# A change to a kernel

A Trainium2 kernel in raw Bass. Each change is traced through the code before it is run; then its result is given, and at the end why.

## The inputs

From the reference program:

~~~python
kernel_name = 'mk_adaln_d1_jaxref_r8_d2fa8e'
~~~

The reference program's inputs, by name, type and shape:

~~~text
L0_attn_x: float32 [2, 512, 256]
L0_attn_w_qkv: float32 [256, 768]
L0_attn_w_o: float32 [256, 256]
L0_attn_dw1: float32 [256, 1, 4, 128]
L0_attn_qkw: float32 [1, 4, 128, 4, 16]
L0_attn_dd_w: float32 [256, 1, 64]
L0_ffn_router_w: float32 [256, 8]
L0_ffn_gate_w: float32 [8, 256, 256]
L0_ffn_up_w: float32 [8, 256, 256]
L0_ffn_down_w: float32 [8, 256, 256]
L0_ffn_shared_gate_w: float32 [256, 256]
L0_ffn_shared_up_w: float32 [256, 256]
L0_ffn_shared_down_w: float32 [256, 256]
L0_c: float32 [2, 256]
L0_wmod: float32 [256, 1536]
~~~

## The kernel

This version passes the check below. Parts that the changes do not touch are left out, as marked.

~~~python
import concourse.bass as bass
from concourse import mybir
from contextlib import ExitStack, contextmanager
P = 128
F32 = mybir.dt.float32
BF16 = mybir.dt.bfloat16
ALU = mybir.AluOpType
ACT = mybir.ActivationFunctionType
AX = mybir.AxisListType
MASKED = 1e30
class Done:
    def __init__(self, sem):
        self.sem, self.base, self.n = sem, 0, 0
    def mark(self, ins, by=1):
        ins.then_inc(self.sem, by)
        self.n += by
        return self.base + self.n
    def now(self):
        return self.base + self.n
    def enter(self, var, per):
        saved = (self.base, self.n)
        self.base, self.n = self.base + self.n + var * per, 0
# ... lines 23 to 25 left out
        self.base, self.n = saved[0], saved[1] + times * per
def adaln_layer(nc, x, w_qkv, w_oT, dw1, qkw, dd_w, router_w, gate_w, up_w, down_w,
                shared_gate, shared_up, shared_down, cT, wmod, slots_in, slots_out, out):
    BT, D = x.shape
    B = cT.shape[1]
    T = BT // B
    NT = BT // P
    TI = T // P
    KT = D // P
    C, _, M4 = qkw.shape
    N = M4 // 4
    HD = D // N
    R = 2
    G = N // 4
# ... lines 40 to 43 left out
    QSCALE = -float(HD) ** -0.5
    LN_EPS, RMS_EPS = 1e-5, 1e-6
    TRI = [P * (t * (t + 1) // 2) for t in range(TI + 1)]
    TRK = [P * (TI * s - s * (s - 1) // 2) for s in range(TI + 1)]
    assert D == 256 and N == 16 and C == 4 and TI == 4 and F == D and E == 8
    assert NSLOT * P >= BT + E * (P - 1) and NSLOT % 4 == 0
    with ExitStack() as ctx:
        def sb(name, shape, dt=F32):
            return ctx.enter_context(nc.sbuf_tensor(name, shape, dt))
        def sem(name):
            return ctx.enter_context(nc.semaphore(name))
        bank = [ctx.enter_context(nc.psum_tensor(f"bank{i}", [P, 512], F32)) for i in range(8)]
        xs = sb("xs", [P, NT, D])
# ... lines 57 to 63 stand in the diff
        mean_var = sb("mean_var", [P, NT, 2])
        nw = sb("nw", [P, 3, 64])
        rstd = sb("rstd", [P, NT])
        rrms = sb("rrms", [P, 64])
        early = sb("early", [P, KT * 3 * D + KT * C * P])
# ... lines 69 to 72 left out
        woT_s = sb("woT_s", [P, KT, D])
# ... lines 74 to 76 left out
        DD = sb("DD", [P, NT, 64])
# ... lines 78 to 87 left out
        QW = part(R * KT, T)
# ... lines 89 to 92 left out
        HQ = sb("HQ", [P, R, TRI[TI]])
        HK = sb("HK", [P, R, TRK[TI]])
        Hp = early[:, :].rearrange("p (r n) -> p r n", r=R)
        O = sb("O", [P, TI, D])
        VK = sb("VK", [P, TI, N, 2, HD])
        QCg = sb("QCg", [P, T])
        KCg = sb("KCg", [P, T])
        Wq2 = sb("Wq2", [P, TI, R, 4])
        Wk2 = sb("Wk2", [P, TI, R, 4])
        DG = sb("DG", [P, 2, TI, R, 2, P])
        late4 = sb("late4", [P, 4096])
        Hk = late4[:, 0:R * TRK[TI]].rearrange("p (r n) -> p r n", r=R)
        VW = DG[:, 0, :, :, :, :].rearrange("p s r j c -> p s r (j c)")
        X = sb("X", [P, 4, T])
        Xf = X[:, :, :].rearrange("p a n -> p (a n)")
        XH = [Xf[:, 0:TRI[TI]], late4[:, R * TRK[TI]:R * TRK[TI] + TRI[TI]]]
        Y = sb("Y", [P, 2, T])
        YT = [Y[:, 1, 2 * P:3 * P], Y[:, 1, 0:2 * P], Xf[:, TRI[TI]:TRI[TI] + 3 * P], Y[:, 0, :]]
        hT = sb("hT", [P, 2, KT, P])
        ZT = [Y[:, 1, 3 * P:4 * P], late4[:, R * TRK[TI] + TRI[TI]:], Xf[:, TRI[TI] + 3 * P:TRI[TI] + 6 * P],
              hT[:, :, :, :].rearrange("p a k t -> p (a k t)")]
        PT = sb("PT", [P, 2, T])
        rowmin = sb("rowmin", [P, 4])
        rowsum = sb("rowsum", [P, 4])
        rsum = sb("rsum", [P, 4])
# ... lines 118 to 124 stand in the diff
        gh = late[:, 1024:2048].rearrange("p (a c t) -> p a c t", a=2, c=C)
        wmod_s = [QC[:, :, :].rearrange("p a b -> p (a b)")[:, 0:6 * D],
                  KC[:, :, :].rearrange("p a b -> p (a b)")[:, 0:6 * D]]
        stackv = late4
        stack = [stackv[:, 512 * i:512 * i + 512] for i in range(5)]
# ... lines 130 to 137 left out
        slot_y = PT[:, :, :].rearrange("p a (b d) -> p (a b) d", d=D)
        slot_xT = O[:, 0:2, :].rearrange("p s (k t) -> p s k t", k=KT)
# ... lines 140 to 145 left out
        before = sb("before", [P, P])
# ... lines 147 to 155 left out
        d_x, d_c, d_wm, d_w, d_out = (sem(n) for n in ("d_x", "d_c", "d_wm", "d_w", "d_out"))
        d_zero, d_gu, d_shared, d_scatter = sem("d_zero"), sem("d_gu"), sem("d_shared"), sem("d_scatter")
        d_slot = [sem(f"d_slot{i}") for i in range(RING)]
        d_y = [sem(f"d_y{i}") for i in range(RING)]
        d_back = [sem(f"d_back{i}") for i in range(NT)]
        dve_done, pool_done = sem("dve_done"), sem("pool_done")
        dve_step, pe_step, pool_step = sem("dve_step"), sem("pe_step"), sem("pool_step")
        pool_ready, ones_ready = sem("pool_ready"), sem("ones_ready")
        c_exp, c_ready, mod_mm, mod_copied = (sem(n) for n in ("c_exp", "c_ready", "mod_mm", "mod_copied"))
        var_ready, root_ready = sem("var_ready"), sem("root_ready")
        h_ready, hT_mm, hT_ready = sem("h_ready"), sem("hT_mm"), sem("hT_ready")
        dwh_mm, g_sq, g_arg, g_tanh, g_ready = (sem(n) for n in ("dwh_mm", "g_sq", "g_arg", "g_tanh", "g_ready"))
        proj_mm, proj_copied = sem("proj_mm"), sem("proj_copied")
# ... lines 169 to 176 stand in the diff
        hp_mm, hp_ready, hv_mm = sem("hp_mm"), sem("hp_ready"), sem("hv_mm")
        o_ready, oT_mm, oT_ready, ao_mm, x1_ready = (sem(n) for n in ("o_ready", "oT_mm", "oT_ready", "ao_mm", "x1_ready"))
        h2_ready, h2_mm, h2_T, r_mm, r_max = (sem(n) for n in ("h2_ready", "h2_mm", "h2_T", "r_mm", "r_max"))
        half_ready, one_ready, rank_mm, rows_scaled, route_ready, slot_known = (
            sem(n) for n in ("half_ready", "one_ready", "rank_mm", "rows_scaled", "route_ready", "slot_known"))
        xT_mm, xT_ready, y_ready, zeros_ready = sem("xT_mm"), sem("xT_ready"), sem("y_ready"), sem("zeros_ready")
        gu_mm, th_ready, hm_ready, hmT_mm, hmT_ready, dn_mm, dn_read, out_ready = (
            sem(n) for n in ("gu_mm", "th_ready", "hm_ready", "hmT_mm", "hmT_ready", "dn_mm", "dn_read", "out_ready"))
        C_LOGIT, C_PT, C_HP, C_ONE, C_E, C_X1 = 16, 8, 8, 1, 2, 1
        STEPS = 4 * TI
        T_LAG = 6
# ... lines 188 to 190 left out
        def counted(done, loop, times, per):
            with loop as var:
                saved = done.enter(var, per)
                yield var
                done.leave(saved, times, per)
        def run_groups(fori, step, lag):
            for k in range(lag):
                step(0, k, False)
            with fori(0, G - 1) as g:
                for k in range(lag, STEPS + lag):
                    step(g, k, False)
            for k in range(lag, STEPS + lag):
                step(G - 1, k, True)
        def bc(ap, axis, n):
            a = ap.unsqueeze(axis)
            shape = list(a.shape)
            shape[axis] = n
            return a.broadcast_to(shape)
# ... lines 209 to 213 left out
        def expert_weights(base, e=None):
# ... lines 215 to 233 left out
        def _(sp):
# ... lines 235 to 243 left out
            sp.dma_start(woT_s[:, :, :], w_oT.rearrange("(k p) n -> p k n", p=P)).then_inc(d_w, 16)
            sp.dma_start(rw_s[:, :, :], router_w.rearrange("(k p) n -> p k n", p=P)).then_inc(d_w, 16)
            sp.wait_ge(zeros_ready, 1)
            sp.dma_start(slots_in.rearrange("(a p) d -> p a d", p=P), bc(zeros, 1, NSLOT)).then_inc(d_zero, 16)
# ... lines 248 to 256 left out
            sp.wait_ge(pair_ready, B * G * 2 * TI + C_ONE)
            load_expert(shared_s, shared_gate, shared_up, shared_down, d_shared)
            for r in range(RING):
                sp.sem_inc(d_y[r], 16)
            with sp.Fori(0, NSLOT // RING) as i:
                for r in range(RING):
                    sp.wait_ge(y_ready, i * RING + (r + 1))
                    sp.dma_start(slots_out[bass.ds(i * (RING * P) + r * P, P), :], slot_y[:, r, :]).then_inc(d_y[r], 16)
            for t in range(NT):
                sp.wait_ge(out_ready, t + 1)
                sp.dma_start(out[P * t:P * (t + 1), :], xs[:, t, :]).then_inc(d_out, 16)
            sp.wait_ge(d_out, 16 * NT)
        @block.gpsimd
# ... lines 270 to 276 stand in the diff
                pool.affine_select(out=m[:, :], in_=m[:, :], compare_op=ALU.not_equal, fill=1.0,
                                   base=0, pattern=[[-1, P]], channel_multiplier=1)
            pool.affine_select(out=mask_b[:, :], in_=mask_b[:, :], compare_op=ALU.is_ge, fill=MASKED,
                               base=0, pattern=[[-1, P]], channel_multiplier=1)
# ... lines 281 to 295 left out
            pool.sem_inc(pair_ready, C_ONE)
            pool.sem_inc(vw_ready, C_ONE)
            pool.wait_ge(d_zero, 16)
            with pool.Fori(0, B) as b:
                pool.wait_ge(stack_act, (b + 1) * 3 * TI)
                pool.wait_ge(stack_dve, (b + 1) * 2 * TI)
                def prepare(g, p, s, after=None):
# ... lines 303 to 305 left out
                    else:
                        pool.wait_ge(term_ready, after)
                    if s == 0:
                        pool.wait_ge(logit_read, (b * G + g) * STEPS + (8 * p + 8 - STEPS + C_LOGIT))
                    pool.sem_inc(pool_step, 1)
# ... lines 311 to 315 left out
                    if s == 0:
                        pool.sem_inc(pool_step, 1)
# ... lines 318 to 329 left out
                pool.wait_ge(x1_ready, b * TI + C_X1)
                pool.sem_inc(pool_step, 1)
                pool.memset(Hk[:, :, :], 0.0)
                pool.memset(Hp[:, :, :], 0.0).then_inc(sums_clear, 1)
                def step(g, k, last):
                    def term(k):
                        t, m = at(k)
                        y = YT[t][:, 0:P * (t + 1)]
                        pool.wait_ge(prod_ready, (b * G + g) * STEPS + (k + 1))
                        pool.sem_inc(pool_step, 1)
                        pool.tensor_tensor(y, y, ZT[t][:, 0:P * (t + 1)], ALU.add).then_inc(term_ready, 1)
# ... lines 341 to 352 left out
                pool.wait_ge(logit_read, (b + 1) * G * STEPS - 8 + C_LOGIT)
# ... lines 354 to 366 left out
            with pool.Fori(0, NSLOT // RING - 1) as i:
                for r in range(RING):
                    pool.wait_ge(xT_mm, i * RING + (r + 1))
                    pool.dma_start(slot_x[:, r, :], slots_in[bass.ds(i * (RING * P) + (RING + r) * P, P), :]).then_inc(d_slot[r], 16)
            for r in range(RING):
                pool.wait_ge(d_y[r], 16 * (NSLOT // RING + 1))
            for t in range(NT):
                pool.indirect_dma_start(out=back[:, t, :], out_offset=None, in_=slots_out[:, :],
                                        in_offset=bass.IndirectOffsetOnAxis(ap=row_of[:, t:t + 1], axis=0)).then_inc(d_back[t], 16)
        @block.scalar
        def _(act):
            act.sem_inc(pt_ready, C_E)
            act.sem_inc(hmT_ready, C_E)
            act.sem_inc(xT_ready, C_E)
            act.sem_inc(proj_copied, C_E)
            act.wait_ge(d_c, 16)
            act.activation(c_e[:, 0, :], c_s[:, :], ACT.Exp, scale=-1.0).then_inc(c_exp, 1)
            for i in range(3 * B):
                act.wait_ge(mod_mm, i + 1)
                act.activation(mod[:, i // 3, 512 * (i % 3):512 * (i % 3) + 512], bank[i][:, :], ACT.Copy).then_inc(mod_copied, 1)
# ... lines 387 to 390 left out
            with act.Fori(0, B) as b:
                for t in range(TI):
                    tile, p = b * TI + t, t % 2
                    bk = bank[4 * p:4 * p + 4]
                    act.wait_ge(hT_mm, tile + 1)
                    act.activation(hT[:, p, :, :], bk[0][:, 0:D].rearrange("p (k t) -> p k t", k=KT), ACT.Copy).then_inc(hT_ready, 1)
                    act.wait_ge(dwh_mm, tile + 1)
                    act.activation(gl[:, p, :], bk[2][:, :], ACT.Square).then_inc(g_sq, 1)
# ... lines 399 to 405 left out
                    act.activation(W[:, tile, :], bk[3][:, 0:D], ACT.Copy, scale=0.5).then_inc(proj_copied, 1)
            root(1, 64)
            with act.Fori(0, B) as b:
                for t in range(TI):
                    tile = b * TI + t
                    act.wait_ge(stack_mm, tile * 5 + 1)
                    act.activation(QC[:, :, P * t:P * (t + 1)], bank[0][:, :].rearrange("p (a t) -> p a t", t=P), ACT.Copy).then_inc(stack_act, 1)
                    act.wait_ge(stack_mm, tile * 5 + 3)
                    act.activation(KC[:, :, P * t:P * (t + 1)], bank[2][:, :].rearrange("p (a t) -> p a t", t=P), ACT.Copy).then_inc(stack_act, 1)
                    act.wait_ge(stack_mm, tile * 5 + 5)
                    act.activation(QT[:, :, P * t:P * (t + 1)], bank[4][:, 0:2 * P].rearrange("p (a t) -> p a t", t=P), ACT.Copy)
                    act.activation(KTr[:, :, P * t:P * (t + 1)], bank[4][:, 2 * P:4 * P].rearrange("p (a t) -> p a t", t=P), ACT.Copy).then_inc(stack_act, 1)
                for t in range(TI):
                    for r in range(R):
                        n = 4 * t + 2 * r
                        act.wait_ge(hh_mm, b * 16 + (n + 1))
                        act.activation(HQ[:, r, TRI[t]:TRI[t + 1]], bank[n % 8][:, 0:P * (t + 1)], ACT.Copy).then_inc(hq_copied, 1)
                act.wait_ge(hq_copied, (b + 1) * 8)
                def step(g, k, last):
                    base = (b * G + g) * STEPS
                    def product(k):
                        t, m = at(k)
                        if k % 8 == 0:
                            act.wait_ge(w2_ready, (b * G + g) * 2 + (k // 8 + 1))
                        act.wait_ge(logit_read, base + (k - 3 + C_LOGIT))
                        act.activation(YT[t][:, 0:P * (t + 1)], HQ[:, 0, TRI[t]:TRI[t + 1]], ACT.Copy, scale=Wq2[:, t, 0, m:m + 1])
                        act.activation(ZT[t][:, 0:P * (t + 1)], HQ[:, 1, TRI[t]:TRI[t + 1]], ACT.Copy,
                                       scale=Wq2[:, t, 1, m:m + 1]).then_inc(prod_ready, 1)
                    def exponential(k):
                        t, m = at(k)
                        x = XH[m % 2][:, TRI[t]:TRI[t + 1]]
                        act.wait_ge(logit_read, base + (k + 1 + C_LOGIT))
                        act.activation(x, x, ACT.Exp, bias=rowmin[:, t:t + 1], scale=-1.0,
                                       accum_out=rowsum[:, t:t + 1]).then_inc(exp_done, 1)
                    def diagonal(k):
                        t, m = at(k)
                        act.wait_ge(rsum_ready, base + (k + 1))
                        act.activation(RD[:, m % 2 * TI + t, :], ident[:, :], ACT.Copy, scale=rsum[:, t:t + 1]).then_inc(rd_ready, 1)
                    def transposed(k):
                        s, m = at(k)
# ... lines 446 to 452 stand in the diff
                    if k >= 1 and (k - 1 < STEPS or not last):
                        diagonal(k - 1)
                    if k + 2 < STEPS or not last:
                        product(k + 2)
                    if k < STEPS or not last:
                        exponential(k)
# ... lines 459 to 470 stand in the diff
                act.activation(x2T[:, :, P * t:P * (t + 1)], bank[t % 2][:, 0:D].rearrange("p (k t) -> p k t", k=KT), ACT.Copy).then_inc(h2_T, 1)
            act.wait_ge(r_max, 1)
            act.activation(rbest[:, :], rbest[:, :], ACT.Tanh, scale=0.5).then_inc(half_ready, 1)
            def step(i, j, last):
                def slot_transposed(j):
                    act.wait_ge(xT_mm, i * RING + (j + 1))
                    act.wait_ge(gu_mm, i * RING + (NT + j - 1))
                    act.activation(slot_xT[:, j % 2, :, :], bank[6 + j % 2][:, 0:D].rearrange("p (k t) -> p k t", k=KT), ACT.Copy).then_inc(xT_ready, 1)
                def tanh(j):
                    act.wait_ge(gu_mm, i * RING + (NT + j + 1))
                    act.wait_ge(hm_ready, i * RING + (NT + j - 1 + C_E))
                    act.activation(Y[:, j % 2, 0:F], bank[j % 2][:, 0:F], ACT.Tanh, scale=0.5).then_inc(th_ready, 1)
                def hidden_transposed(j):
                    act.wait_ge(hmT_mm, i * RING + (NT + j + 1 + C_E))
                    act.wait_ge(dn_mm, i * RING + (NT + j - 1 + C_E))
                    act.activation(hT[:, j % 2, :, :], bank[2 + j % 2][:, 0:F].rearrange("p (k t) -> p k t", k=KT), ACT.Copy).then_inc(hmT_ready, 1)
                if j >= 0 and there(j, last):
                    slot_transposed(j)
                if there(j - 2, last):
                    hidden_transposed(j - 2)
                if there(j - 1, last):
                    tanh(j - 1)
            run_experts(act.Fori, step)
        @block.vector
        def _(dve):
            done = Done(dve_done)
            def wait(v):
                dve.wait_ge(dve_done, v)
# ... lines 499 to 504 stand in the diff
            dve.memset(ones[:, :], 1.0).then_inc(ones_ready, 1)
            dve.wait_ge(ones_ready, 1)
            dve.wait_ge(c_exp, 1)
            wait(done.mark(dve.tensor_scalar(c_e[:, 1, :], c_e[:, 0, :], 1.0, None, ALU.add)))
            wait(done.mark(dve.reciprocal(c_e[:, 2, :], c_e[:, 1, :])))
            wait(done.mark(dve.tensor_tensor(c_e[:, 0, :], c_e[:, 2, :], c_s[:, :], ALU.mult)))
            for i in range(KT * B):
                ins = dve.tensor_scalar(c_rows[i], ones[:, :], c_e[:, 0, i:i + 1], None, ALU.mult)
            ins.then_inc(c_ready, 1)
            def layernorm_stats():
# ... lines 515 to 520 left out
                dve.tensor_scalar(nw[:, 0, 0:NT], mean_var[:, :, 1], LN_EPS, None, ALU.add).then_inc(var_ready, 1)
            def rsqrt(i, n, r):
                dve.wait_ge(root_ready, i + 1)
                wait(done.mark(dve.reciprocal(r, nw[:, 1, 0:n])))
                wait(done.mark(dve.tensor_tensor(nw[:, 2, 0:n], r, r, ALU.mult)))
                wait(done.mark(dve.tensor_tensor(nw[:, 2, 0:n], nw[:, 2, 0:n], nw[:, 0, 0:n], ALU.mult)))
                wait(done.mark(dve.tensor_scalar(nw[:, 2, 0:n], nw[:, 2, 0:n], -0.5, 1.5, ALU.mult, ALU.add)))
                wait(done.mark(dve.tensor_tensor(r, r, nw[:, 2, 0:n], ALU.mult)))
# ... lines 529 to 534 left out
            for o in (2, 5):
# ... lines 536 to 540 left out
                wait(done.mark(dve.scalar_tensor_tensor(low, gate, -0.25, low, ALU.min, ALU.mult)))
                wait(done.mark(dve.tensor_tensor(gate, up, low, ALU.add)))
            def modulated(dst, tile, b, scale, shift):
                wait(done.mark(dve.tensor_scalar(dst, xs[:, tile, :], mean_var[:, tile, 0:1], rstd[:, bass.ds(tile, 1)], ALU.subtract, ALU.mult)))
                wait(done.mark(dve.tensor_tensor(dst, dst, mod[:, b, scale * D:(scale + 1) * D], ALU.mult)))
                return dve.tensor_tensor(dst, dst, mod[:, b, shift * D:(shift + 1) * D], ALU.add)
            PER = 3 * TI
            with dve.Fori(0, B) as b:
                saved = done.enter(b, PER)
                modulated(h[:, 0, :], b * TI, b, 1, 0).then_inc(h_ready, 1)
                for t in range(TI):
# ... lines 552 to 556 left out
                    wait(done.mark(dve.tensor_scalar(gl[:, p, :], gl[:, p, :], 0.044715, 1.0, ALU.mult, ALU.add)))
                    dve.tensor_tensor(gl[:, p, :], pre[:, :], gl[:, p, :], ALU.mult).then_inc(g_arg, 1)
                    dve.wait_ge(g_tanh, tile + 1)
                    dve.scalar_tensor_tensor(gh[:, p, :, :].rearrange("p c t -> p (c t)"), gl[:, p, :], 1.0, pre[:, :], ALU.add, ALU.mult).then_inc(g_ready, 1)
                done.leave(saved, B, PER)
            dve.wait_ge(proj_copied, NT + C_E)
            w1 = W[:, :, :].rearrange("p t (c i n) -> p (t c) (i n)", c=C, i=4)[:, :, 0:2 * N]
            wait(done.mark(dve.tensor_tensor(sq.rearrange("p (a b) -> p a b", b=2 * N), w1, w1, ALU.mult)))
            wait(done.mark(dve.tensor_reduce(nw[:, 0, :], sq.rearrange("p (a b) -> p a b", b=N), AX.X, ALU.add)))
            dve.tensor_scalar(nw[:, 0, :], nw[:, 0, :], 1.0 / N, RMS_EPS, ALU.mult, ALU.add).then_inc(var_ready, 1)
            rsqrt(1, 64, rrms[:, :])
            w1 = W[:, :, :].rearrange("p t (c i n) -> p (t c) i n", c=C, i=4)[:, :, 0:2, :]
            done.mark(dve.tensor_tensor(w1, w1, bc(rrms[:, :].rearrange("p (a i) -> p a i", i=2), 3, N), ALU.mult))
            for o in (0, 2 * N):
# ... lines 571 to 577 stand in the diff
                    tile = b * TI + t
                    w = weights_of(tile)
                    q3 = QK[:, tile, 0:D].rearrange("p (n h) -> p n h", n=N)
                    k3 = QK[:, tile, D:2 * D].rearrange("p (n h) -> p n h", n=N)
                    qc = stack[0].rearrange("p (n u h) -> p n u h", n=N, u=2)
                    kc = stack[2].rearrange("p (n u h) -> p n u h", n=N, u=2)
# ... lines 584 to 586 left out
                    dve.tensor_tensor(qc[:, :, 0, :], q3, bc(DD[:, tile, 0:N], 2, HD), ALU.mult)
                    dve.tensor_copy(qc[:, :, 1, :], q3).then_inc(stack_ready, 1)
                    for r in range(R):
                        ins = dve.tensor_tensor(stack[1][:, r * D:(r + 1) * D].rearrange("p (n h) -> p n h", n=N), q3, bc(w[:, 0, r, :], 2, HD), ALU.mult)
                    ins.then_inc(stack_ready, 1)
                    dve.tensor_copy(kc[:, :, 0, :], k3)
                    dve.tensor_tensor(kc[:, :, 1, :], k3, bc(DD[:, tile, N:2 * N], 2, HD), ALU.mult).then_inc(stack_ready, 1)
                    for r in range(R):
                        ins = dve.tensor_tensor(stack[3][:, r * D:(r + 1) * D].rearrange("p (n h) -> p n h", n=N), k3, bc(w[:, 1, r, :], 2, HD), ALU.mult)
                    ins.then_inc(stack_ready, 1)
                    v3 = V[:, tile, :].rearrange("p (n h) -> p n h", n=N)
                    dve.tensor_copy(VK[:, t, :, 0, :], v3)
                    done.mark(dve.tensor_tensor(VK[:, t, :, 1, :], v3, bc(DD[:, tile, 3 * N:4 * N], 2, HD), ALU.mult))
# ... lines 600 to 602 left out
                for s in range(TI):
                    for r in range(R):
# ... lines 605 to 608 left out
                dve.sem_inc(dve_step, 1)
                def step(g, k, last):
                    base = (b * G + g) * STEPS
                    def logits(k):
                        t, m = at(k)
                        dve.wait_ge(logit_mm, base + (k + 1))
                        dve.wait_ge(term_ready, base + (k + 1))
# ... lines 616 to 622 stand in the diff
                        t, m = at(k)
                        dve.wait_ge(exp_done, base + (k + 1))
                        dve.reciprocal(rsum[:, t:t + 1], rowsum[:, t:t + 1]).then_inc(rsum_ready, 1)
                    def weights(k):
                        t, m = at(k)
                        dve.wait_ge(rsum_ready, base + (k + 1))
                        dve.wait_ge(hp_added, base + (k - 3 + C_HP))
                        head = g * 4 + (m + k // STEPS * 4)
                        w = W[:, :, :].rearrange("p t w -> p (t w)")[:, bass.ds(b * (TI * C * M4) + head + (t * C * M4 + 2 * M4), 2 * N)]
                        dve.tensor_scalar(w1r[:, t, :], w[:, 0:N + 1:N], rsum[:, t:t + 1], None, ALU.mult).then_inc(w1r_ready, 1)
                    def query_sums(k):
                        t, m = at(k)
                        dve.wait_ge(w1r_ready, base + (k + 1))
                        dve.wait_ge(hp_added, base + (k - 3 + C_HP))
                        for r in range(R):
                            hp = Hp[:, r, TRI[t]:TRI[t + 1]]
                            ins = dve.scalar_tensor_tensor(hp, XH[m % 2][:, TRI[t]:TRI[t + 1]], w1r[:, t, r:r + 1], hp, ALU.mult, ALU.add)
                        ins.then_inc(hp_added, 1)
                    def key_sums(k):
                        s, m = at(k)
                        dve.wait_ge(pt_ready, base + (k + 1 + C_E))
                        dve.wait_ge(hk_added, base + (k - 3 + C_HP))
                        for r in range(R):
# ... lines 646 to 651 stand in the diff
                        logits(k)
                    if k >= 1 and (k - 1 < STEPS or not last):
                        if k == 1:
                            dve.wait_ge(sums_clear, b + 1)
# ... lines 656 to 682 stand in the diff
            rsqrt(2, NT, rstd[:, :])
            for t in range(NT):
                modulated(rows[:, t, :], t, t // TI, 4, 3).then_inc(h2_ready, 1)
            dve.wait_ge(r_mm, 1)
            wait(done.mark(dve.tensor_copy(rl[:, :, :], bank[2][:, 0:NT * E].rearrange("p (t e) -> p t e", e=E))))
            wait(done.mark(dve.tensor_reduce(rbest[:, :], rl[:, :, :], AX.X, ALU.max)))
            dve.tensor_tensor(rone[:, :, :], rl[:, :, :], bc(rbest[:, :], 2, E), ALU.is_equal).then_inc(r_max, 1)
            dve.wait_ge(r_max, 1)
            wait(done.mark(dve.tensor_scalar(rl[:, :, :], bc(eio[:, :], 1, NT), -float(E), None, ALU.add)))
            wait(done.mark(dve.tensor_tensor(rone[:, :, :], rone[:, :, :], rl[:, :, :], ALU.mult)))
            wait(done.mark(dve.tensor_reduce(rstd[:, :], rone[:, :, :], AX.X, ALU.min)))
            dve.tensor_tensor(rone[:, :, :], rl[:, :, :], bc(rstd[:, :], 2, E), ALU.is_equal).then_inc(one_ready, 1)
            dve.wait_ge(one_ready, 1)
            dve.wait_ge(half_ready, 1)
            wait(done.mark(dve.tensor_scalar(rbest[:, :], rbest[:, :], 0.5, 0.5, ALU.mult, ALU.add)))
            for t in range(NT):
                dve.tensor_scalar(rows[:, t, :], rows[:, t, :], rbest[:, t:t + 1], None, ALU.mult).then_inc(rows_scaled, 1)
# ... lines 700 to 703 left out
            wait(done.mark(dve.tensor_tensor(need, bc(rank[:, 0, :], 2, NT), bc(start_of[:, :], 1, E), ALU.is_gt)))
            wait(done.mark(dve.tensor_reduce(tiles_of[:, 0, :], need, AX.X, ALU.add)))
            prior = ecmp[:, 0:E * E].rearrange("p (e f) -> p e f", f=E)
            wait(done.mark(dve.tensor_tensor(prior, bc(tiles_of[:, 0, :], 1, E), below[:, :, :], ALU.mult)))
            wait(done.mark(dve.tensor_reduce(tiles_of[:, 1, :], prior, AX.X, ALU.add)))
            v = done.mark(dve.tensor_tensor(tiles_of[:, 2, :], tiles_of[:, 0, :], tiles_of[:, 1, :], ALU.add))
            wait(done.mark(dve.scalar_tensor_tensor(rank[:, :, :], bc(tiles_of[:, 1, :], 1, NT), float(P),
                                                    bank[3][:, 0:NT * E].rearrange("p (t e) -> p t e", e=E), ALU.mult, ALU.add)))
            wait(done.mark(dve.tensor_tensor(rank[:, :, :], rank[:, :, :], rone[:, :, :], ALU.mult)))
            wait(done.mark(dve.tensor_reduce(row_f[:, :], rank[:, :, :], AX.X, ALU.add)))
            dve.tensor_copy(row_of[:, :], row_f[:, :]).then_inc(route_ready, 1)
            ended = ecmp[:, :].rearrange("p (s e) -> p s e", e=E)
            wait(done.mark(dve.tensor_tensor(ended, bc(tiles_of[:, 2, :], 1, NSLOT), bc(slot_no[:, :], 2, E), ALU.is_le)))
            wait(done.mark(dve.tensor_reduce(slot_e[:, :], ended, AX.X, ALU.add)))
            dve.tensor_scalar(slot_expert[:, :], slot_e[:, :], float(E - 1), None, ALU.min).then_inc(slot_known, 1)
            def step(i, j, last):
                def hidden(j):
                    p = j % 2
                    dve.wait_ge(th_ready, i * RING + (NT + j + 1))
                    wait(done.mark(dve.scalar_tensor_tensor(Y[:, p, 0:F], Y[:, p, 0:F], 1.0, bank[p][:, 0:F], ALU.add, ALU.mult)))
                    dve.wait_ge(hmT_mm, i * RING + (NT + j - 1 + C_E))
                    dve.scalar_tensor_tensor(X[:, p, 0:F], bank[p][:, F:2 * F], 0.5, Y[:, p, 0:F], ALU.mult, ALU.mult).then_inc(hm_ready, 1)
                def output(j):
                    y = bank[4 + j % 2][:, 0:D]
                    dve.wait_ge(dn_mm, i * RING + (NT + j + 1 + C_E))
                    if j < 0:
                        t = NT + j
                        dve.tensor_tensor(ou[:, t % 2, :], y, mod[:, t // TI, 5 * D:6 * D], ALU.mult).then_inc(dn_read, 1)
                        dve.wait_ge(dn_read, t + 1 + C_E)
                        v = done.mark(dve.tensor_tensor(xs[:, t, :], xs[:, t, :], ou[:, t % 2, :], ALU.add))
                        wait(v)
                    else:
# ... lines 736 to 738 left out
                        dve.wait_ge(dn_read, i * RING + (NT + j + 1 + C_E))
                        dve.sem_inc(y_ready, 1)
# ... lines 741 to 744 left out
            def fori(lo, hi):
                return counted(done, dve.Fori(lo, hi), hi - lo, RING)
            run_experts(fori, step)
            for t in range(NT):
# ... lines 749 to 751 left out
                wait(done.mark(dve.tensor_tensor(ou[:, t % 2, :], back[:, t, :], mod[:, t // TI, 5 * D:6 * D], ALU.mult)))
                dve.tensor_tensor(xs[:, t, :], xs[:, t, :], ou[:, t % 2, :], ALU.add).then_inc(out_ready, 1)
        @block.tensor
        def _(pe):
            pe.sem_inc(pt_mm, C_PT)
            pe.sem_inc(pv_mm, C_E)
            pe.sem_inc(hmT_mm, C_E)
            pe.sem_inc(dn_mm, C_E)
# ... lines 760 to 769 left out
            with pe.Fori(0, B) as b:
                for t in range(TI):
                    tile, p = b * TI + t, t % 2
                    bk = bank[4 * p:4 * p + 4]
                    pe.wait_ge(h_ready, tile + 1)
                    pe.wait_ge(proj_copied, tile - 1 + C_E)
# ... lines 776 to 793 left out
            pe.wait_ge(proj_copied, NT + C_E)
            with pe.Fori(0, B) as b:
                for t in range(TI):
# ... lines 797 to 800 left out
                    for i in range(4):
                        pe.wait_ge(stack_ready, 4 * tile + i + 1)
                        for a in range(4):
                            mm = pe.transpose(bank[i][:, a * P:(a + 1) * P], stack[i][:, a * P:(a + 1) * P], ident[:, :])
                        mm.then_inc(stack_mm, 1)
                    for a in range(4):
                        mm = pe.transpose(bank[4][:, a * P:(a + 1) * P], stack[4][:, a * P:(a + 1) * P], ident[:, :])
# ... lines 808 to 810 left out
                for t in range(TI):
                    for r in range(R):
                        for side in range(2):
                            n = 4 * t + 2 * r + side
                            bk = bank[n % 8]
# ... lines 816 to 818 left out
                            for k in range(KT):
                                if side == 0:
                                    mm = pe.matmul(bk[:, 0:P * (t + 1)], QW[:, r * KT + k, P * t:P * (t + 1)], KTr[:, k, 0:P * (t + 1)], start=(k == 0), stop=(k == KT - 1))
                                else:
                                    mm = pe.matmul(bk[:, 0:P * (TI - t)], KW[:, r * KT + k, P * t:P * (t + 1)], QT[:, k, P * t:T], start=(k == 0), stop=(k == KT - 1))
                            mm.then_inc(hh_mm, 1)
# ... lines 825 to 842 stand in the diff
                                  start=True, stop=False, tile_position=(row, 0))
                        for s in range(t + 1):
                            for r in range(R):
                                off = TRK[s] + P * (t - s)
                                pe.matmul(bk[:, s * P:(s + 1) * P], HK[:, r, off:off + P], DG[:, p, s, r, j, :], start=False, stop=False)
                        pe.matmul(bk[:, t * P:(t + 1) * P], ident_b[:, :], mask_b[:, :], start=False, stop=True).then_inc(logit_mm, 1)
                    def transposes(k):
                        s, m = at(k)
# ... lines 851 to 867 stand in the diff
                    if k >= T_LAG and (k - T_LAG < STEPS or not last):
                        transposes(k - T_LAG)
                    if k >= T_LAG + 1:
                        values(k - T_LAG - 1)
                run_groups(pe.Fori, step, T_LAG + 1)
# ... lines 873 to 905 stand in the diff
                    pe.wait_ge(h2_T, t - 1)
                for k in range(KT):
                    mm = pe.transpose(bank[t % 2][:, k * P:(k + 1) * P], rows[:, t, k * P:(k + 1) * P], ident[:, :])
                mm.then_inc(h2_mm, 1)
# ... lines 910 to 915 left out
            def routing():
                flat = rone[:, :, :].rearrange("p t e -> p (t e)")
                pe.wait_ge(one_ready, 1)
                pe.matmul(bank[3][:, 0:NT * E], before[:, :], flat, start=True, stop=False, skip_group_check=True)
                for d in range(1, NT):
                    pe.matmul(bank[3][:, d * E:NT * E], ones[:, :], flat[:, 0:(NT - d) * E], start=False, stop=(d == NT - 1), skip_group_check=True)
                for t in range(NT):
                    mm = pe.matmul(bank[3][:, NT * E:(NT + 1) * E], ones[:, :], flat[:, t * E:(t + 1) * E], start=False, stop=(t == NT - 1), skip_group_check=True)
                mm.then_inc(rank_mm, 1)
            def step(i, j, last):
                def slot_transposes(j):
# ... lines 927 to 931 left out
                    pe.wait_ge(xT_ready, i * RING + (j - 1 + C_E))
# ... lines 933 to 937 left out
                def gate_up(j):
# ... lines 939 to 942 left out
                    else:
                        pe.wait_ge(xT_ready, i * RING + (j + 1 + C_E))
                        src, (w, _) = slot_xT[:, j % 2, :, :], expert_weights(big, expert_of(j))
                    pe.wait_ge(hm_ready, i * RING + (NT + j - 1 + C_E))
# ... lines 947 to 949 left out
                def hidden_transposes(j):
                    pe.wait_ge(hm_ready, i * RING + (NT + j + 1 + C_E))
                    pe.wait_ge(hmT_ready, i * RING + (NT + j - 1 + C_E))
# ... lines 953 to 957 left out
                def down(j):
                    _, w = expert_weights(shared_s) if j < 0 else expert_weights(big, expert_of(j))
                    pe.wait_ge(hmT_ready, i * RING + (NT + j + 1 + C_E))
                    pe.wait_ge(dn_read, i * RING + (NT + j - 1 + C_E))
# ... lines 962 to 1014 left out
~~~

## The check

Each version is built for the chip and then run in the instruction-level simulator with its race detector on. The run must end, and the outputs must be finite and agree with the reference within bounds. A version can fail by a data race, a semaphore race, a deadlock, NaN or inf, wrong values, a read of memory that it has not written, or a refusal by the build. The simulator fills memory that was never written with NaN and refuses most reads of bytes that still belong to an earlier tile.

## Change 1, to the kernel above

~~~diff
--- before.py
+++ after.py
@@ -57,7 +57,6 @@
         mod = sb("mod", [P, B, 6 * D])
         ident = sb("ident", [P, P])
         ident_b = sb("ident_b", [P, P], BF16)
-        zero_b = sb("zero_b", [P, P], BF16)
         mask_b = sb("mask_b", [P, P], BF16)
         ones = sb("ones", [P, P])
         stats = sb("stats", [P, NT, 6])
@@ -118,7 +117,7 @@
         w1r = sb("w1r", [P, TI, R])
         ou = sb("ou", [P, 2, D])
         c_rows = [Y[:, i // 2, D + P * (i % 2):D + P * (i % 2) + P] for i in range(KT * B)]
-        RD = O[:, :, :].rearrange("p a (b c) -> p (a b) c", b=2)
+        RD = sb("RD", [P, 2 * TI, P])
         h = Y[:, :, 0:D]
         late = DG[:, 1, :, :, :, :].rearrange("p a b c d -> p (a b c d)")
         gl = late[:, 0:1024].rearrange("p (a n) -> p a n", a=2)
@@ -169,8 +168,8 @@
         stack_ready, stack_mm, stack_act, stack_dve = (sem(n) for n in ("stack_ready", "stack_mm", "stack_act", "stack_dve"))
         hh_mm, hq_copied, hk_copied = sem("hh_mm"), sem("hq_copied"), sem("hk_copied")
         rows_ready, w2_ready, pair_ready, vw_ready = sem("rows_ready"), sem("w2_ready"), sem("pair_ready"), sem("vw_ready")
-        clear_mm, sums_clear, term_ready, rsum_ready, w1r_ready, rd_ready, hk_added = (
-            sem(n) for n in ("clear_mm", "sums_clear", "term_ready", "rsum_ready", "w1r_ready", "rd_ready", "hk_added"))
+        own_read, sums_clear, term_ready, rsum_ready, w1r_ready, rd_ready, hk_added = (
+            sem(n) for n in ("own_read", "sums_clear", "term_ready", "rsum_ready", "w1r_ready", "rd_ready", "hk_added"))
         logit_mm, logit_read, prod_ready = sem("logit_mm"), sem("logit_read"), sem("prod_ready")
         exp_done, hp_added = sem("exp_done"), sem("hp_added")
         pt_mm, pt_ready, pv_mm = sem("pt_mm"), sem("pt_ready"), sem("pv_mm")
@@ -270,7 +269,6 @@
         def _(pool):
             pool.memset(ident[:, :], 0.0)
             pool.memset(mask_b[:, :], 0.0)
-            pool.memset(zero_b[:, :], 0.0)
             pool.memset(ident_b[:, :], 0.0).then_inc(pool_done, 1)
             pool.wait_ge(pool_done, 1)
             for m in (ident, ident_b):
@@ -446,7 +444,7 @@
                         act.wait_ge(pt_mm, base + (k + 1 + C_PT))
                         act.wait_ge(pv_mm, base + (k - 1 + C_E))
                         act.wait_ge(hk_added, base + (k - 1 + C_HP))
-                        act.activation(PT[:, k % 2, 0:P * (TI - s)], bank[2 + k % 2][:, 0:P * (TI - s)], ACT.Copy).then_inc(pt_ready, 1)
+                        act.activation(PT[:, k % 2, 0:P * (TI - s)], bank[4 + k % 2][:, 0:P * (TI - s)], ACT.Copy).then_inc(pt_ready, 1)
                     if k == 0:
                         product(0)
                         product(1)
@@ -459,12 +457,17 @@
                     if k >= T_LAG:
                         transposed(k - T_LAG)
                 run_groups(act.Fori, step, T_LAG)
-                for t in range(TI):
-                    for r in range(R):
-                        act.wait_ge(hp_mm, b * 8 + (2 * t + r + 1))
-                        act.activation(X[:, r, 0:P * (t + 1)], bank[r][:, 0:P * (t + 1)], ACT.Copy).then_inc(hp_ready, 1)
-                    act.wait_ge(oT_mm, b * TI + t + 1)
-                    act.activation(hT[:, 0, :, :], bank[3][:, 0:D].rearrange("p (k t) -> p k t", k=KT), ACT.Copy).then_inc(oT_ready, 1)
+                for i in range(TI + 2):
+                    if i >= 2:
+                        t = i - 2
+                        act.wait_ge(oT_mm, b * TI + t + 1)
+                        act.activation(hT[:, t % 2, :, :], bank[6 + t % 2][:, D:2 * D].rearrange("p (k t) -> p k t", k=KT), ACT.Copy).then_inc(oT_ready, 1)
+                    if i < TI:
+                        if i >= 2:
+                            act.wait_ge(hv_mm, b * TI + i - 1)
+                        for r in range(R):
+                            act.wait_ge(hp_mm, b * 8 + (2 * i + r + 1))
+                            act.activation(X[:, i % 2 * 2 + r, 0:P * (i + 1)], bank[i % 2 * 2 + r][:, 0:P * (i + 1)], ACT.Copy).then_inc(hp_ready, 1)
             root(2, NT)
             for t in range(NT):
                 act.wait_ge(h2_mm, t + 1)
@@ -499,6 +502,7 @@
             dve.sem_inc(logit_read, C_LOGIT)
             dve.sem_inc(hp_added, C_HP)
             dve.sem_inc(hk_added, C_HP)
+            dve.sem_inc(own_read, C_E)
             dve.sem_inc(x1_ready, C_X1)
             dve.sem_inc(hm_ready, C_E)
             dve.sem_inc(dn_read, C_E)
@@ -571,7 +575,7 @@
                 v = done.mark(dve.tensor_scalar(DD[:, :, o:o + N], DD[:, :, o:o + N], 1.0, None, ALU.add))
             wait(v)
             dve.wait_ge(pool_ready, 1)
-            PER_B = TI + TI * 3
+            PER_B = TI + 2 * G + TI * 2
             with dve.Fori(0, B) as b:
                 saved_b = done.enter(b, PER_B)
                 for t in range(TI):
@@ -616,7 +620,7 @@
                         dve.wait_ge(pt_mm, base + (k - 7 + C_PT))
                         dve.wait_ge(hp_added, base + (k - 7 + C_HP))
                         dve.sem_inc(dve_step, 1)
-                        dve.tensor_tensor_reduce(out=XH[m % 2][:, TRI[t]:TRI[t + 1]], in0=bank[k % 2][:, 0:P * (t + 1)], in1=YT[t][:, 0:P * (t + 1)],
+                        dve.tensor_tensor_reduce(out=XH[m % 2][:, TRI[t]:TRI[t + 1]], in0=bank[k % 4][:, 0:P * (t + 1)], in1=YT[t][:, 0:P * (t + 1)],
                                                  scale=1.0, scalar=3e38, op0=ALU.add, op1=ALU.min,
                                                  accum_out=rowmin[:, t:t + 1]).then_inc(logit_read, 1)
                     def sum_inverted(k):
@@ -646,6 +650,13 @@
                             hk = Hk[:, r, TRK[s]:TRK[s + 1]]
                             ins = dve.scalar_tensor_tensor(hk, PT[:, k % 2, 0:P * (TI - s)], weight(b, s, 3, r, g * 4 + (m + k // STEPS * 4)), hk, ALU.mult, ALU.add)
                         ins.then_inc(hk_added, 1)
+                    def own_outputs(p):
+                        n0 = g * 4 + 2 * p
+                        own = bank[6 + p][:, 0:TI * 4 * HD].rearrange("p (t j u h) -> p t j u h", t=TI, j=2, u=2)
+                        o = O[:, :, bass.ds(n0 * HD, 2 * HD)].rearrange("p t (j h) -> p t j h", j=2)
+                        dve.wait_ge(pv_mm, base + (8 * p + 8 + C_E))
+                        wait(done.mark(dve.tensor_tensor(o, own[:, :, :, 0, :], bc(DD[:, bass.ds(b * TI, TI), bass.ds(n0 + 2 * N, 2)], 3, HD), ALU.mult)))
+                        dve.tensor_tensor(o, own[:, :, :, 1, :], o, ALU.add).then_inc(own_read, 1)
                     if k >= 1 and (k - 1 < STEPS or not last):
                         sum_inverted(k - 1)
                     if k < STEPS or not last:
@@ -656,27 +667,40 @@
                         weights(k - 1)
                         query_sums(k - 1)
                     if k >= T_LAG + 1:
-                        key_sums(k - T_LAG - 1)
-                run_groups(dve.Fori, step, T_LAG + 1)
-                for t in range(TI):
-                    tile = b * TI + t
+                        if k - T_LAG - 1 < STEPS:
+                            key_sums(k - T_LAG - 1)
+                        if (k - T_LAG - 1) % 8 == 0 and k > 8:
+                            own_outputs((k - T_LAG - 1) // 8 - 1)
+                def fori(lo, hi):
+                    return counted(done, dve.Fori(lo, hi), hi - lo, 2)
+                run_groups(fori, step, T_LAG + 2)
+                def combine(t):
+                    tile, p = b * TI + t, t % 2
                     w = weights_of(tile)
-                    own = bank[4 + t][:, :].rearrange("p (n u h) -> p n u h", n=N, u=2)
-                    o3 = O[:, t, :].rearrange("p (n h) -> p n h", n=N)
                     dve.wait_ge(hv_mm, tile + 1)
-                    done.mark(dve.tensor_tensor(o3, own[:, :, 0, :], bc(DD[:, tile, 2 * N:3 * N], 2, HD), ALU.mult))
                     for r in range(R):
                         ins = dve.tensor_tensor(ou[:, r, :].rearrange("p (n h) -> p n h", n=N),
-                                                bank[2][:, r * D:(r + 1) * D].rearrange("p (n h) -> p n h", n=N),
+                                                bank[4 + p][:, r * D:(r + 1) * D].rearrange("p (n h) -> p n h", n=N),
                                                 bc(w[:, 2, 2 + r, :], 2, HD), ALU.mult)
                     wait(done.mark(ins))
-                    dve.tensor_tensor(o3, own[:, :, 1, :], o3, ALU.add).then_inc(o_ready, 1)
+                    dve.tensor_tensor(O[:, t, :], bank[6 + p][:, 0:D], O[:, t, :], ALU.add).then_inc(o_ready, 1)
                     dve.tensor_tensor(ou[:, 0, :], ou[:, 0, :], ou[:, 1, :], ALU.add).then_inc(o_ready, 1)
                     dve.wait_ge(o_ready, tile * 3 + 2)
                     dve.tensor_tensor(O[:, t, :], O[:, t, :], ou[:, 0, :], ALU.add).then_inc(o_ready, 1)
+                    dve.wait_ge(o_ready, tile * 3 + 3)
+                def residual(t):
+                    tile, p = b * TI + t, t % 2
                     dve.wait_ge(ao_mm, tile + 1)
-                    wait(done.mark(dve.tensor_tensor(ou[:, 0, :], bank[3][:, D:2 * D], mod[:, b, 2 * D:3 * D], ALU.mult)))
+                    wait(done.mark(dve.tensor_tensor(ou[:, 0, :], bank[6 + p][:, 0:D], mod[:, b, 2 * D:3 * D], ALU.mult)))
                     dve.tensor_tensor(xs[:, tile, :], xs[:, tile, :], ou[:, 0, :], ALU.add).then_inc(x1_ready, 1)
+                    dve.wait_ge(x1_ready, tile + 1 + C_X1)
+                wait(done.now())
+                dve.wait_ge(own_read, (b + 1) * G * 2 + C_E)
+                for i in range(TI + 1):
+                    if i < TI:
+                        combine(i)
+                    if i >= 1:
+                        residual(i - 1)
                 done.leave(saved_b, B, PER_B)
             dve.wait_ge(x1_ready, NT + C_X1)
             layernorm_stats()
@@ -825,18 +849,15 @@
                 pe.wait_ge(hq_copied, (b + 1) * 8)
                 pe.wait_ge(hk_copied, (b + 1) * 8)
                 pe.sem_inc(pe_step, 1)
-                for t in range(TI):
-                    for a in range(4):
-                        mm = pe.matmul(bank[4 + t][:, a * P:(a + 1) * P], zero_b[:, :], ident_b[:, :], start=(a == 0), stop=(a == 3), skip_group_check=True)
                 def step(g, k, last):
                     base = (b * G + g) * STEPS
                     def logits(k):
                         t, m = at(k)
                         row, p, j = 32 * m, m // 2, m % 2
-                        bk = bank[k % 2]
+                        bk = bank[k % 4]
                         if k % 8 == 0:
                             pe.wait_ge(pair_ready, (b * G + g) * (2 * TI) + ((k // 8 + 1) * TI + C_ONE))
-                        pe.wait_ge(logit_read, base + (k - 1 + C_LOGIT))
+                        pe.wait_ge(logit_read, base + (k - 3 + C_LOGIT))
                         pe.sem_inc(pe_step, 1)
                         pe.matmul(bk[:, 0:P * (t + 1)], QCg[row:row + 32, P * t:P * (t + 1)],
                                   KCg[row:row + 32, 0:P * (t + 1)],
@@ -851,17 +872,21 @@
                         pe.wait_ge(rd_ready, base + (k - s + TI))
                         pe.wait_ge(pt_ready, base + (k - 1 + C_E))
                         for t in range(s, TI):
-                            mm = pe.matmul(bank[2 + k % 2][:, (t - s) * P:(t - s + 1) * P], XH[m % 2][:, TRI[t] + s * P:TRI[t] + (s + 1) * P],
+                            mm = pe.matmul(bank[4 + k % 2][:, (t - s) * P:(t - s + 1) * P], XH[m % 2][:, TRI[t] + s * P:TRI[t] + (s + 1) * P],
                                            RD[:, m % 2 * TI + t, :], start=True, stop=True)
                         mm.then_inc(pt_mm, 1)
                     def values(k):
                         s, m = at(k)
                         pe.wait_ge(pt_ready, base + (k + 1 + C_E))
                         head = g * 4 + (m + k // STEPS * 4)
+                        p, j = m // 2, m % 2
+                        if s == 0 and j == 0:
+                            pe.wait_ge(own_read, (b * G + g) * 2 + (k // 8 - 1 + C_E))
+                            pe.sem_inc(pe_step, 1)
                         for t in range(s, TI):
-                            mm = pe.matmul(bank[4 + t][:, bass.ds(head * (2 * HD), 2 * HD)], PT[:, k % 2, (t - s) * P:(t - s + 1) * P],
+                            mm = pe.matmul(bank[6 + p][:, (t * 2 + j) * 2 * HD:(t * 2 + j + 1) * 2 * HD], PT[:, k % 2, (t - s) * P:(t - s + 1) * P],
                                            VK[:, s, bass.ds(head, 1), :, :].rearrange("p a u h -> p (a u h)"),
-                                           start=False, stop=(s == t), skip_group_check=True)
+                                           start=(s == 0 and t == 0 and j == 0), stop=(s == t), skip_group_check=True)
                         mm.then_inc(pv_mm, 1)
                     if k < STEPS or not last:
                         logits(k)
@@ -873,33 +898,49 @@
                 pe.wait_ge(hp_added, (b + 1) * G * STEPS + C_HP)
                 pe.wait_ge(hk_added, (b + 1) * G * STEPS + C_HP)
                 pe.wait_ge(vw_ready, b + 1 + C_ONE)
-                for t in range(TI):
-                    tile = b * TI + t
-                    if t > 0:
-                        pe.wait_ge(x1_ready, tile + C_X1)
+                pe.wait_ge(own_read, (b + 1) * G * 2 + C_E)
+                def sums_transposes(t):
+                    if t >= 2:
+                        pe.wait_ge(hp_ready, b * 8 + 2 * t - 2)
                     for r in range(R):
                         for s in range(t + 1):
-                            mm = pe.transpose(bank[r][:, s * P:(s + 1) * P], Hp[:, r, TRI[t] + s * P:TRI[t] + (s + 1) * P], ident[:, :])
+                            mm = pe.transpose(bank[t % 2 * 2 + r][:, s * P:(s + 1) * P], Hp[:, r, TRI[t] + s * P:TRI[t] + (s + 1) * P], ident[:, :])
                         mm.then_inc(hp_mm, 1)
+                def sums_values(t):
+                    p = t % 2
                     pe.wait_ge(hp_ready, b * 8 + (2 * t + 2))
+                    if t >= 2:
+                        pe.wait_ge(x1_ready, b * TI + (t - 1 + C_X1))
                     for r in range(R):
                         for s in range(t + 1):
-                            mm = pe.matmul(bank[2][:, r * D:(r + 1) * D], X[:, r, s * P:(s + 1) * P],
-                                           VK[:, s, :, 0, :], start=(s == 0), stop=(s == t))
-                    own = bank[4 + t][:, :].rearrange("p (n u h) -> p n u h", n=N, u=2)[:, :, 1, :]
+                            pe.matmul(bank[4 + p][:, r * D:(r + 1) * D], X[:, p * 2 + r, s * P:(s + 1) * P],
+                                      VK[:, s, :, 0, :], start=(s == 0), stop=(s == t))
                     for r in range(R):
                         for s in range(t + 1):
                             off = TRK[s] + P * (t - s)
-                            mm = pe.matmul(own, Hk[:, r, off:off + P], VW[:, s, r, :], start=False, stop=(r == R - 1 and s == t), skip_group_check=True)
+                            mm = pe.matmul(bank[6 + p][:, 0:D], Hk[:, r, off:off + P], VW[:, s, r, :], start=(r == 0 and s == 0), stop=(r == R - 1 and s == t))
                     mm.then_inc(hv_mm, 1)
-                    pe.wait_ge(o_ready, (tile + 1) * 3)
+                def output_transposes(t):
+                    pe.wait_ge(o_ready, (b * TI + t + 1) * 3)
                     for k in range(KT):
-                        mm = pe.transpose(bank[3][:, k * P:(k + 1) * P], O[:, t, k * P:(k + 1) * P], ident[:, :])
+                        mm = pe.transpose(bank[6 + t % 2][:, D + k * P:D + (k + 1) * P], O[:, t, k * P:(k + 1) * P], ident[:, :])
                     mm.then_inc(oT_mm, 1)
-                    pe.wait_ge(oT_ready, tile + 1)
+                def projection(t):
+                    pe.wait_ge(oT_ready, b * TI + t + 1)
                     for k in range(KT):
-                        mm = pe.matmul(bank[3][:, D:2 * D], hT[:, 0, k, :], woT_s[:, k, :], start=(k == 0), stop=(k == KT - 1))
+                        mm = pe.matmul(bank[6 + t % 2][:, 0:D], hT[:, t % 2, k, :], woT_s[:, k, :], start=(k == 0), stop=(k == KT - 1))
                     mm.then_inc(ao_mm, 1)
+                for i in range(TI + 2):
+                    if i < TI:
+                        sums_transposes(i)
+                    if i >= 2:
+                        output_transposes(i - 2)
+                    if 1 <= i < TI + 1:
+                        sums_values(i - 1) if i < 3 else None
+                    if i >= 2:
+                        projection(i - 2)
+                    if 3 <= i < TI + 1:
+                        sums_values(i - 1)
             for t in range(NT):
                 pe.wait_ge(h2_ready, t + 1)
                 if t >= 2:
~~~

### Trace

1. The diff, hunk by hunk.
- Buffers: `zero_b` goes (256 B per partition). `RD` becomes its own tensor `[P, 8, 128]` F32 (4096 B) and no longer aliases `O`.
- Semaphores: `clear_mm` goes and `own_read` comes, seeded with `C_E` = 2 by DVE.
- GpSimd: the memset of `zero_b` goes.
- ACT `transposed` reads `bank[4 + k % 2]` instead of `bank[2 + k % 2]`. The ACT tail is pipelined over `TI + 2` trips, using X pairs, hT halves and banks 0-3 and 6-7.
- DVE: `PER_B` becomes TI + 2G + 2TI = 20. Logits are read from `bank[k % 4]`. `own_outputs` is added, `key_sums` gets a guard, the lag becomes `T_LAG + 2`, and the tail is split into `combine` and `residual`.
- PE: the zero matmuls go, logits use four banks, transposes go to 4/5, and values go to `bank[6 + p]` with a start flag. The tail is pipelined.

2. Which step is which? `at` is left out, but `rd_ready, base + (k - s + TI)` in `transposes` fits t = k % 4, m = k // 4: all four diagonals of m must be ready. So a group has 16 steps, and p = 0 for k 0-7, 1 for k 8-15.

3. Logit banks. PE writes `bank[k % 4]` after `logit_read >= base + k - 3 + 16`. The previous tenant is k - 4, whose read brings the count to 16 + base + k - 3. The values are equal, so the reuse is ordered.

4. Transpose banks 4/5. The writer for k needs `pt_ready >= base + k - 1 + 2`, which is the copy of k - 2, the previous tenant. That orders them. Banks 0-3, 4-5 and 6-7 are disjoint for the group phase.

5. Accumulation in `bank[6 + p]`. The first matmul of a pair has s = 0, t = 0, j = 0 and `start=True`. It clears the bank's bits over all four quadrants. Columns `(t*2+j)*32` run from 0 to 255, each first written with its bit clear (overwrite) and then accumulated over s. The Trainium skill's PSUM page describes exactly this idiom for disjoint columns. j = 1 does not start again, so the partial sums survive.

6. Does a new pair overwrite one not yet read? For pair q = (b*G+g)*2 + k//8 the wait is `own_read >= q - 1 + 2`. Pair q - 2 being read gives 2 + (q - 2) + 1 = q + 1. Equal again; ordered.

7. Counts of `done`. `own_outputs` marks once, at k - 7 = 8 and k - 7 = 16, so two per loop trip, matching `counted(..., 2)`. Three trips plus the last group give 8; the stack phase gives 4, combine 4 and residual 4. The total of 20 equals `PER_B`.

8. The lag of DVE. `run_groups` runs `step(0, k)` for k in `range(lag)`, then each group over `range(lag, STEPS + lag)`. With the lag 7 of the old code a group ran k = 7..22, so `key_sums(k - 7)` took 0..15. With lag 8 the prologue runs k = 0..7 and a group runs k = 8..23.
- Prologue, k = 7: `key_sums(0)` of group 0. Present.
- Group 0, k = 8..22: `key_sums(1)`..`key_sums(15)`.
- Group 0, k = 23: k - 7 = 16, which stands for item 0 of group 1. The guard is `if k - T_LAG - 1 < STEPS:`, that is 16 < 16, false. Nothing is done.
- Group 1, k = 8: `key_sums(1)`.
The neighbouring guards read `... < STEPS or not last`; this one lacks `or not last`. Is item 0 of groups 1, 2 and 3 made anywhere else? The only other path is the prologue, with g = 0. So it is skipped three times per b.

9. What depends on it? `key_sums` ends in `ins.then_inc(hk_added, 1)`, and the printed seed is `dve.sem_inc(hk_added, C_HP)` = 8. Consumers are:
- DVE itself: `base + (k - 3 + C_HP)`. For global index i it needs 8 + i - 3 and has 8 + i - skipped. With at most 3 skipped in b = 0 this still passes.
- ACT `transposed`: `base + (k - 1 + C_HP)`, so index i needs 7 + i.
- PE: `(b + 1) * G * STEPS + C_HP` = 72 at the end of b = 0.

10. ACT, run by hand. Group 1: i = 17 needs 24, and items 0..15 give 24. i = 18 needs 25; item 16 is missing, but item 17 gives 25, and it needs only `transposed(17)`. Group 1 therefore survives, in tighter lockstep. All of its items give 8 + 31 = 39 after i = 31.
Group 2: i = 32 needs 39, which is met. i = 33 needs 40. Item 32 is skipped, so the next increment comes from `key_sums` of i = 33, which waits for `pt_ready >= 33 + 1 + 2` = 36. The seed of 2 plus copies 0..32 give 35; the 36th is the very `transposed(33)` now waiting. The cycle is closed between ACT and DVE.

11. Could this reading depend on hidden lines? The DVE lines inside `key_sums` are printed, with one increment on `ins`. The loop helper is printed. Even without the ACT cycle, PE's wait for 72 could see at most 8 + 61 = 69.

12. The tail, briefly. `combine(t)` reads banks 4+p and 6+p after `hv_mm`. `sums_values(t)` for t >= 2 waits for `x1_ready` of t - 2, which covers both banks. X pairs are rewritten after `hv_mm` of i - 2. `output_transposes` starts after `o_ready` shows the bank's columns read. These accesses are ordered.

13. Space. Growth is 4096 - 256 = 3840 B per partition; the total cannot be formed from the printed lines. Operands are legal: DVE reads one PSUM input beside an SBUF one, and ACT writes SBUF.

14. Weighing. Banks, bits and counters hold up. The certain fault is the missing `key_sums(0)` for groups after the first: the wait on `hk_added` can never be met in group 2 of b = 0, on any schedule, before any output exists. Missing Hk terms would also make the values wrong, but execution would not get that far. The forecast is a hang, with a small residual risk of a refusal over space.

Verdict before the run: it deadlocks (chance of passing: 2 in 100).

### Result

The version deadlocked.

~~~text
DeadlockException: Deadlock detected!
simulate(): machine quiescent with 9 timeline(s) still parked — deadlock:
  Core 0: ACT waits for DVE, DVE waits for ACT.
  The program has branches, so an instruction said to be still to come may never run.
  Core 0: ACT is stuck at I-1408 (Activation, kernel.py:447): hk_added (Sem165) is 39 and must be >= 40. DVE I-2858 (TensorScalarPtr, kernel.py:651) adds 1 on each pass of its loop, and DVE is stuck in that loop at I-2911; 30 more instructions would add to it.
  Core 0: DVE is stuck at I-2911 (RegisterAlu, just before kernel.py:651): pt_ready (Sem172) is 35 and must be >= 36. ACT I-1387 (Activation, kernel.py:447) adds 1 on each pass of its loop, and ACT is stuck in that loop at I-1408; 31 more instructions would add to it.
  Core 0: PL is stuck at I-468 (EventSemaphore, just before kernel.py:338): prod_ready (Sem168) is 42 and must be >= 43. ACT I-1279 (Activation, kernel.py:430) adds 1 on each pass of its loop, and ACT is stuck in that loop at I-1408; 31 more instructions would add to it.
  Core 0: PE is stuck at I-6890 (FusedRegOps, just before kernel.py:887): pt_ready (Sem172) is 35 and must be >= 36. ACT I-1387 (Activation, kernel.py:447) adds 1 on each pass of its loop, and ACT is stuck in that loop at I-1408; 31 more i
~~~

## Trying a fix

Steps 8 to 10 found this: ACT holds `hk_added` at 39 of 40 and DVE holds `pt_ready` at 35 of 36, because the guard skips item 0 of later groups. PE is stuck too; its line is cut. The guard needs `or not last`, as its neighbours have.

~~~diff
--- before.py
+++ after.py
@@ -668,5 +668,5 @@
                         query_sums(k - 1)
                     if k >= T_LAG + 1:
-                        if k - T_LAG - 1 < STEPS:
+                        if k - T_LAG - 1 < STEPS or not last:
                             key_sums(k - T_LAG - 1)
                         if (k - T_LAG - 1) % 8 == 0 and k > 8:
~~~

At k = 23 `key_sums(16)` now serves item 0 of the next group, so every b adds 64 to `hk_added` and PE's final wait is met. `own_outputs(1)` follows it, but values of the next group's first pair need only `own_outputs(0)`, so no new cycle appears. The `done` count stays 20. The pipelined tail, never reached before, is the remaining risk; its waits read as ordered, so a pass is likely. Chance of passing: 86 in 100.

The patched version passed the check.

The run confirms the guard: both batches finish and the pipelined tail raises no race or wrong values; no chip ran the patched version. It cures the fault, restoring a required item, not an extra wait, and gives up nothing of the change. No other hunk was tested alone. The word "holds" above has the engines the wrong way round: ACT waits on `hk_added`, which `key_sums` on DVE raises, and DVE waits on `pt_ready`, which ACT's copies raise.

## Why change 1 failed

The deciding rule comes from the code: `base` grows by `STEPS` per group, so each wait assumes one increment per item. Before the change the lag of 7 made item 0 of each group at that group's own k = 7, inside the same loop pass, so no guard was needed.

A chip would hang too (not run): the waits form a cycle in the code, and the Trainium skill's page on debugging hangs lists unsatisfiable semaphore waits as a cause.

The trace in hindsight. Step 8 decided it, by unrolling k = 8 to 23 and finding the guard false at 16; step 10 carried it to the exact waits. Recounted, step 11 also holds. Step 2 inferred `at` from a wait expression, since its lines are left out, and the space total of step 13 could not be formed. The first result settles the space doubt, because the program was built and simulated. The tail ordering of step 12 was not reached by that run; the patched version ran through the tail unchanged and passed.

To carry over. When the lag of a software-pipelined loop grows, list the item indices that one group produces, including any past the group's end. Check that each guard still admits those items when another group follows, since the prologue supplies the early items of the first group only.
